# A change to a kernel

A Trainium2 kernel in Tile for eight cores. Each change is traced through the code before it is run; then its result is given, and at the end why.

## The inputs

From the reference program:

~~~python
kernel_name = 'mk_adaln_d1_jaxref_r4_47b42b'
~~~

The reference program's inputs, by name, type and shape, before any split over the cores:

~~~text
L0_attn_input_: bfloat16 [4, 512, 512]
L0_attn_in_proj_w: bfloat16 [3136, 512]
L0_attn_conv1d_weight: bfloat16 [2048, 1, 4]
L0_attn_conv1d_bias: bfloat16 [2048]
L0_attn_z_bias: bfloat16 [1024]
L0_attn_D: bfloat16 [64]
L0_attn_out_proj_w: bfloat16 [512, 1024]
L0_ffn_weight: bfloat16 [512, 512]
L0_ffn_bias: bfloat16 [512]
L0_c: bfloat16 [4, 512]
L0_wmod: bfloat16 [512, 3072]
~~~

## The kernel

This version passes the check below.

~~~python
import numpy as np
import ml_dtypes
import concourse.bass as bass
import concourse.tile as tile
from concourse import mybir
from concourse.libnrt import ArmIdentity
from concourse.kernels.custom_comms.operand import get_peer_info
F32 = mybir.dt.float32
BF = mybir.dt.bfloat16
AF = mybir.ActivationFunctionType
OP = mybir.AluOpType
ET = mybir.EngineType
NARMS = 128
BIG = 1.0e30
def input_shard_spec():
    ab = ("core_a", "core_b")
    return {
        "L0_attn_input_": (ab, None, None),
        "L0_c": (ab, None),
    }
I32 = mybir.dt.int32
def _consts():
    bf = ml_dtypes.bfloat16
    i = np.arange(128)
    same = (i[:, None] // 64) == (i[None, :] // 64)
    tri = ((i[:, None] <= i[None, :]) & same).astype(np.float32)
    striu = ((i[:, None] > i[None, :]) & same).astype(np.float32)
    ind = np.zeros((128, 2, 128), np.float32)
    ind[:64, 0, :] = 1.0
    ind[64:, 1, :] = 1.0
    f32c = np.concatenate([tri, striu, ind.reshape(128, 256)], axis=1)
    ohe = np.zeros((64, 4, 128), np.float32)
    for g in range(4):
        for m in range(128):
            ohe[(m // 16) * 4 + g, g, m] = -1.0
            ohe[32 + (m // 16) * 4 + g, g, m] = -1.0
    roh = np.zeros((16, 8, 64), np.float32)
    for r in range(16):
        roh[r, r % 8, :] = 1.0
    lc = np.zeros((68, 2, 64), np.float32)
    for k in range(64):
        lc[k, :, k + 1:] = 0.0
        for z in range(64):
            if z > k:
                lc[k, :, z] = -BIG
    for cp in range(2):
        for hl in range(2):
            lc[64 + cp * 2 + hl, cp, :] = -1.0
    return f32c, ohe.reshape(64, 512).astype(bf), roh.reshape(16, 512).astype(bf), lc.reshape(68, 128).astype(bf)
def kernel(tc, ins, outs):
    nc = tc.nc
    x_d = ins["L0_attn_input_"]
    w_d = ins["L0_attn_in_proj_w"]
    cw_d = ins["L0_attn_conv1d_weight"]
    cb_d = ins["L0_attn_conv1d_bias"]
    zb_d = ins["L0_attn_z_bias"]
    D_d = ins["L0_attn_D"]
    wo_d = ins["L0_attn_out_proj_w"]
    wf_d = ins["L0_ffn_weight"]
    fb_d = ins["L0_ffn_bias"]
    c_d = ins["L0_c"]
    wm_d = ins["L0_wmod"]
    out_d = outs[0]
    f32c_np, ohe_np, roh_np, lc_np = _consts()
    f32c_d = nc.inline_tensor(f32c_np)
    ohe_d = nc.inline_tensor(ohe_np)
    roh_d = nc.inline_tensor(roh_np)
    lc_d = nc.inline_tensor(lc_np)
    scr = nc.dram_tensor("s_scr", (64, 512), BF)
    par_s = nc.sync.partition_id() % 2
    par_g = nc.gpsimd.partition_id() % 2
    par_p = nc.tensor.partition_id() % 2
    ds = bass.ds
    arms = [ArmIdentity(k, n=NARMS) for k in range(NARMS)]
    by_logical = {a.logical: a for a in arms}
    groups = [list(range(8))]
    def peer(arm, r):
        base = arm.logical - arm.logical % 8
        return get_peer_info(arm.pa, by_logical[base + r].pa)
    from contextlib import ExitStack
    with ExitStack() as es:
        sb = es.enter_context(tc.sbuf_pool(name="sb", bufs=1))
        wk = es.enter_context(tc.sbuf_pool(name="wk", bufs=2))
        ps = es.enter_context(tc.psum_pool(name="ps", bufs=8))
        rg = sb.tile([128, 2, 4, 128], BF, name="rg")
        fin = sb.tile([128, 8, 2, 512], BF, name="fin")
        cc = es.enter_context(tc.collective(replica_groups=groups, shared_outs=[rg[:], fin[:]], sems=4))
        es.enter_context(tc.manual_schedule(engines={ET.PE, ET.Activation, ET.DVE, ET.SP}))
        def pf(name):
            return ps.tile([128, 512], F32, name=name, tag="b")
        def pb(name):
            return ps.tile([128, 1024], BF, name=name, tag="b")
        V, A, G = nc.vector, nc.scalar, nc.gpsimd
        x = sb.tile([128, 4, 512], BF, name="x", tag="m_x")
        x_v = x_d[0].rearrange("(t p) d -> p t d", p=128)
        cT = sb.tile([128, 4], BF, name="cT")
        A.dma_start(out=cT[:], in_=c_d[0].rearrange("(k p) -> p k", p=128))
        nc.sync.dma_start(out=x[:, 0:2], in_=x_v[:, 0:2])
        nc.sync.dma_start(out=x[:, 2:4], in_=x_v[:, 2:4])
        wn = sb.tile([128, 12, 512], BF, name="wn", tag="m_wn")
        wdt = sb.tile([32, 512], BF, name="wdt")
        def wload(dst, base, blocks, step):
            nc.sync.dma_start(
                out=dst,
                in_=w_d[ds(base + par_s * step, blocks * 128), :].rearrange("(b p) d -> p b d", p=128),
            )
        wload(wn[:, 4:6, :], 1024, 2, 256)
        wload(wn[:, 6:8, :], 1536, 2, 256)
        nc.sync.dma_start(out=wdt[:], in_=w_d[ds(3072 + par_s * 32, 32), :])
        wm1 = sb.tile([128, 4, 1024], BF, name="wm1", tag="m_w1")
        wm_v = wm_d.rearrange("(k p) e -> p k e", p=128)
        nc.sync.dma_start(out=wm1[:, 0:2], in_=wm_v[:, 0:2, 0:1024])
        nc.sync.dma_start(out=wm1[:, 2:4], in_=wm_v[:, 2:4, 0:1024])
        wload(wn[:, 0:4, :], 0, 4, 512)
        f32c = sb.tile([128, 512], F32, name="f32c")
        nc.sync.dma_start(out=f32c[:], in_=f32c_d[:, :])
        tri = f32c[:, 0:128]
        striu = f32c[:, 128:256]
        wload(wn[:, 8:12, :], 2048, 4, 512)
        R = sb.tile([84, 16, 512], BF, name="R")
        L = sb.tile([84, 16, 128], BF, name="L")
        nc.sync.dma_start(out=R[68:84], in_=roh_d[:, :].unsqueeze(1).to_broadcast([16, 16, 512]))
        nc.sync.dma_start(out=L[0:68], in_=lc_d[:, :].unsqueeze(1).to_broadcast([68, 16, 128]))
        ohe_t = sb.tile([64, 4, 128], BF, name="ohe")
        nc.sync.dma_start(out=ohe_t[:].rearrange("p g m -> p (g m)"), in_=ohe_d[:, :])
        cw = sb.tile([128, 8, 4], BF, name="cw")
        cbt = sb.tile([128, 8], BF, name="cbt")
        zbt = sb.tile([128, 4], BF, name="zbt")
        ident = sb.tile([128, 128], BF, name="ident")
        G.memset(ident[:], 1.0)
        G.affine_select(out=ident[:], in_=ident[:], pattern=[[-1, 128]], compare_op=OP.is_equal,
                        fill=0.0, base=0, channel_multiplier=1)
        regions = ((4, 2, 1024, 256), (6, 2, 1536, 256), (0, 4, 0, 512))
        for (o, n, base, step) in regions:
            G.dma_start(out=cw[:, o:o + n, :],
                        in_=cw_d[ds(base + par_g * step, n * 128), 0, :].rearrange("(b p) k -> p b k", p=128))
        for (o, n, base, step) in regions:
            G.dma_start(out=cbt[:, o:o + n],
                        in_=cb_d[ds(base + par_g * step, n * 128)].rearrange("(b p) -> p b", p=128))
        G.dma_start(out=zbt[:], in_=zb_d[ds(par_g * 512, 512)].rearrange("(b p) -> p b", p=128))
        Db = sb.tile([128, 32], BF, name="Db")
        G.dma_start(out=Db[:], in_=D_d[ds(par_g * 32, 32)].partition_broadcast(128))
        fbt = sb.tile([128, 4], BF, name="fbt")
        G.dma_start(out=fbt[:], in_=fb_d[:].rearrange("(b p) -> p b", p=128))
        raw = sb.tile([128, 8, 515], BF, name="raw")
        G.memset(raw[:, :, 0:3], 0.0)
        dg = sb.tile([128, 32, 128], BF, name="dg")
        for (o, n) in ((4, 4), (0, 4)):
            G.affine_select(
                out=dg[:, o * 4:(o + n) * 4, :],
                in_=cw[:, o:o + n, :].rearrange("p b k -> p (b k)").unsqueeze(2).to_broadcast([128, n * 4, 128]),
                pattern=[[0, n * 4], [-1, 128]], compare_op=OP.is_equal, fill=0.0, base=0,
                channel_multiplier=1,
            )
        cbf = sb.tile([128, 8], F32, name="cbf")
        G.tensor_copy(out=cbf[:], in_=cbt[:])
        zbf = sb.tile([128, 4], F32, name="zbf")
        G.tensor_copy(out=zbf[:], in_=zbt[:])
        Xp = sb.tile([128, 4, 16, 64], BF, name="Xp")
        G.memset(Xp[:], 0.0)
        won = sb.tile([128, 2, 4, 512], BF, name="won")
        wo_v = wo_d.rearrange("(b p) e -> p b e", p=128)
        nc.sync.dma_start(out=won[:, 0], in_=wo_v[:, :, ds(par_s * 512, 512)])
        nc.sync.dma_start(out=won[:, 1], in_=wo_v[:, :, ds((1 - par_s) * 512, 512)])
        wm2 = sb.tile([128, 4, 2048], BF, name="wm2")
        nc.sync.dma_start(out=wm2[:], in_=wm_v[:, :, 1024:3072])
        wfn = sb.tile([128, 4, 512], BF, name="wfn")
        nc.sync.dma_start(out=wfn[:], in_=wf_d.rearrange("(b p) e -> p b e", p=128))
        xm = sb.tile([128, 2, 512], BF, name="xm")
        for r in range(2):
            nc.sync.dma_start(out=xm[:, r, :], in_=x_d[0, ds(r * 256 + par_s * 128, 128), :])
        scT = sb.tile([128, 4], BF, name="scT")
        A.activation(out=scT[:], in_=cT[:], func=AF.Silu)
        V.tensor_copy(out=R[0:64].rearrange("k a (h s) -> k (a h) s", s=64),
                      in_=ident[0:64, 0:64].unsqueeze(1).to_broadcast([64, 128, 64]))
        def rsqrt(var, n, nm):
            v = sb.tile([128, n], F32, name="rv" + nm)
            y = sb.tile([128, n], F32, name="ry" + nm)
            t = sb.tile([128, n], F32, name="rt" + nm)
            yi = sb.tile([128, n], I32, name="ri" + nm)
            V.tensor_scalar(out=v[:], in0=var, scalar1=1e-5, scalar2=None, op0=OP.add)
            V.tensor_scalar(out=yi[:], in0=v[:].bitcast(I32), scalar1=1, scalar2=None, op0=OP.arith_shift_right)
            V.tensor_scalar(out=yi[:], in0=yi[:], scalar1=-1.0, scalar2=float(0x5F3759DF), op0=OP.mult, op1=OP.add)
            g = yi[:].bitcast(F32)
            for it in range(2):
                V.tensor_tensor(out=t[:], in0=g, in1=g, op=OP.mult)
                V.scalar_tensor_tensor(out=t[:], in0=t[:], scalar=-0.5, in1=v[:], op0=OP.mult, op1=OP.mult)
                V.scalar_tensor_tensor(out=y[:], in0=t[:], scalar=1.5, in1=g, op0=OP.add, op1=OP.mult)
                g = y[:]
            return y
        st1 = sb.tile([128, 4, 6], F32, name="st1")
        mv1 = sb.tile([128, 4, 2], F32, name="mv1")
        for t in range(4):
            V.bn_stats(out=st1[:, t, :], in_=x[:, t, :])
        for t in range(4):
            V.bn_aggr(out=mv1[:, t, :], in_=st1[:, t, :])
        rs1 = rsqrt(mv1[:, :, 1], 4, "a")
        nm1 = sb.tile([128, 4], F32, name="nm1")
        V.scalar_tensor_tensor(out=nm1[:], in0=mv1[:, :, 0], scalar=-1.0, in1=rs1[:], op0=OP.mult, op1=OP.mult)
        xn = sb.tile([128, 4, 512], BF, name="xn", tag="m_xn")
        for t in (0, 1, 2):
            V.tensor_scalar(out=xn[:, t, :], in0=x[:, t, :], scalar1=rs1[:, t:t + 1], scalar2=nm1[:, t:t + 1],
                            op0=OP.mult, op1=OP.add)
        def evac(eng, out, in_):
            if eng is A:
                A.copy(out=out, in_=in_)
            else:
                V.tensor_copy(out=out, in_=in_)
        WT = sb.tile([128, 4, 1536], BF, name="WT")
        wtd = sb.tile([128, 4, 32], BF, name="wtd")
        def wtrans(bp, eng):
            tps = pb("wtps")
            v = tps[:].rearrange("p (b k q) -> p b k q", b=2, k=4)
            for b2 in range(2):
                for k in range(4):
                    nc.tensor.transpose(v[:, b2, k, :], wn[:, bp * 2 + b2, k * 128:(k + 1) * 128], ident[:])
            evac(eng, WT[:, :, bp * 256:(bp + 1) * 256].rearrange("p k (b q) -> p b k q", b=2), v)
        wtrans(2, A)
        wtrans(3, A)
        tpd = pb("wtps")
        vd = tpd[:, 0:128].rearrange("p (k q) -> p k q", k=4)
        for k in range(4):
            nc.tensor.transpose(vd[:, k, :], wdt[:, k * 128:(k + 1) * 128], ident[0:32, 0:32])
        A.copy(out=wtd[:], in_=vd)
        A.activation(out=xn[:, 3, :], in_=x[:, 3, :], func=AF.Identity, scale=rs1[:, 3:4], bias=nm1[:, 3:4])
        hv = []
        for tp in range(2):
            tps = pb("hps")
            v = tps[:].rearrange("p (t k q) -> p t k q", t=2, k=4)
            hv.append(v)
            for t2 in range(2):
                for k in range(4):
                    nc.tensor.transpose(v[:, t2, k, :], xn[:, tp * 2 + t2, k * 128:(k + 1) * 128], ident[:])
        mps = pf("mps")
        for k in range(4):
            for j in range(8):
                nc.tensor.matmul(mps[:, j:j + 1], lhsT=wm1[:, k, j * 128:(j + 1) * 128], rhs=scT[:, k:k + 1],
                                 start=(k == 0 and j == 0), stop=(k == 3), skip_group_check=True)
        mod1 = sb.tile([128, 8], F32, name="mod1")
        V.tensor_copy(out=mod1[:, 0:4], in_=mps[:, 0:4])
        V.tensor_scalar(out=mod1[:, 4:8], in0=mps[:, 4:8], scalar1=1.0, scalar2=None, op0=OP.add)
        hT = sb.tile([128, 4, 512], BF, name="hT", tag="m_h")
        for k in range(4):
            for tp in range(2):
                o = hT[:, k, tp * 256:(tp + 1) * 256].rearrange("p (t q) -> p t q", t=2)
                if tp == 1 and k in (1, 3):
                    A.activation(out=o, in_=hv[tp][:, :, k, :], func=AF.Identity, scale=mod1[:, 4 + k:5 + k],
                                 bias=mod1[:, k:k + 1])
                else:
                    V.tensor_scalar(out=o, in0=hv[tp][:, :, k, :], scalar1=mod1[:, 4 + k:5 + k],
                                    scalar2=mod1[:, k:k + 1], op0=OP.mult, op1=OP.add)
        dps = pf("dps")
        dpv = dps[:, 0:128].rearrange("p (t h) -> p t h", t=4)
        for t in range(4):
            for k in range(4):
                nc.tensor.matmul(dpv[:, t, :], lhsT=hT[:, k, t * 128:(t + 1) * 128], rhs=wtd[:, k, :],
                                 start=(k == 0), stop=(k == 3))
        dt = sb.tile([128, 4, 32], F32, name="dt")
        dtf = dt[:].rearrange("p t h -> p (t h)")
        A.activation(out=dtf, in_=dps[:, 0:128], func=AF.Softplus)
        cv = sb.tile([128, 8, 512], BF, name="cv")
        zs = sb.tile([128, 4, 512], BF, name="zs")
        bs = cv[:, 4:6, :]
        cs = cv[:, 6:8, :]
        def proj(e, eng):
            p1 = pf("p1")
            for k in range(4):
                nc.tensor.matmul(p1[:], lhsT=WT[:, k, e * 128:(e + 1) * 128], rhs=hT[:, k, :], start=(k == 0), stop=(k == 3))
            if e < 8:
                evac(eng, raw[:, e, 3:515], p1[:])
            else:
                A.activation(out=zs[:, e - 8, :], in_=p1[:], func=AF.Silu, bias=zbf[:, e - 8:e - 7])
        def conv(e):
            p2 = pf("p2")
            for k in range(4):
                nc.tensor.matmul(p2[:], lhsT=dg[:, e * 4 + k, :], rhs=raw[:, e, k:k + 512], start=(k == 0), stop=(k == 3))
            A.activation(out=cv[:, e, :], in_=p2[:], func=AF.Silu, bias=cbf[:, e:e + 1])
        dt2 = sb.tile([128, 4, 2, 8, 4], F32, name="dt2")
        ST = sb.tile([64, 512], BF, name="ST")
        dec = sb.tile([128, 2, 4, 2, 8], F32, name="dec")
        decs = sb.tile([128, 4, 32], F32, name="decs")
        rdt = sb.tile([128, 4, 32], F32, name="rdt")
        def cums():
            for a in range(2):
                V.tensor_copy(out=dt2[:, :, a], in_=dt[:].rearrange("p t (g h) -> p t h g", g=4))
            sps = pf("sps")
            for t in range(4):
                nc.tensor.matmul(sps[0:64, t * 128:(t + 1) * 128],
                                 lhsT=dt2[:, t].rearrange("p a h g -> p (a h g)"), rhs=tri, start=True, stop=True)
            V.tensor_copy(out=ST[:], in_=sps[0:64, :])
            V.tensor_tensor(out=ST[32:64, :], in0=sps[32:64, :], in1=ST[32:64, :], op=OP.subtract)
            nc.sync.dma_start(out=scr[:, :], in_=ST[:])
            nc.sync.dma_start(out=L[68:84].rearrange("p a z -> p (a z)"),
                              in_=scr[:, :].rearrange("(a g) t -> a (g t)", g=4))
            for hl in range(2):
                for cp in range(2):
                    row = 64 + cp * 2 + hl
                    nc.sync.dma_start(
                        out=R[row:row + 1, :, :].rearrange("o a (h s) -> o a h s", s=64),
                        in_=bass.AP(tensor=scr, offset=hl * 16384 + cp * 64, ap=[[16384, 1], [128, 16], [2048, 8], [1, 64]]))
        tps_ = []
        def totals():
            tp_ = pf("tot")
            tps_.append(tp_)
            tv = tp_[:, 0:256].rearrange("p (c n) -> p c n", c=2)
            for cp in range(2):
                nc.tensor.matmul(tv[:, cp, :], lhsT=f32c[:, 256 + cp * 128:384 + cp * 128], rhs=dtf, start=True, stop=True)
            nc.tensor.matmul(tp_[:, 256:384], lhsT=striu, rhs=dtf, start=True, stop=True)
            for g2 in range(2):
                for cp in range(2):
                    src = tv[g2 * 64:(g2 + 1) * 64, cp, :].rearrange("p (t a b h) -> p t a b h", t=4, a=2, b=2)
                    A.activation(out=dec[g2 * 64:(g2 + 1) * 64, cp], in_=src[:, :, :, g2, :], func=AF.Exp, scale=-1.0)
            A.activation(out=decs[:].rearrange("p t h -> p (t h)"), in_=tp_[:, 256:384], func=AF.Exp, scale=-1.0)
            V.reciprocal(out=rdt[:], in_=dt[:])
            V.tensor_tensor(out=rdt[:], in0=rdt[:], in1=Db[:].unsqueeze(1).to_broadcast([128, 4, 32]), op=OP.mult)
        EX = sb.tile([128, 3, 4, 512], BF, name="EX", tag="m_wn")
        E = EX[:, 0]
        Xs = EX[:, 1]
        Xd = EX[:, 2]
        Bt = sb.tile([128, 4, 256], BF, name="Bt")
        def xb(t):
            xp = pb("xp")
            for j in range(6):
                nc.tensor.transpose(xp[:, j * 128:(j + 1) * 128], cv[:, j, t * 128:(t + 1) * 128], ident[:])
            xv = xp[:, 0:512].rearrange("p (h q) -> p h q", q=16)
            xq = xp[:, 0:512].rearrange("p (h a q) -> p h a q", a=2, q=16)
            pq = Xp[:, t].rearrange("p h (b q) -> p h b q", q=16)
            A.copy(out=pq[:, :, 0:4:3, :], in_=xq)
            A.copy(out=Bt[:, t, :], in_=xp[:, 512:768])
            V.tensor_tensor(out=Xs[:, t, :].rearrange("p (h q) -> p h q", q=16), in0=xv,
                            in1=decs[:, t, :].unsqueeze(2).to_broadcast([128, 32, 16]), op=OP.mult)
            G.tensor_tensor(out=Xd[:, t, :].rearrange("p (h a q) -> p h a q", a=2, q=16), in0=pq[:, :, 0:4:3, :],
                            in1=rdt[:, t, :].rearrange("p (h a) -> p h a", a=2).unsqueeze(3).to_broadcast([128, 16, 2, 16]),
                            op=OP.mult)
        Gs = sb.tile([128, 4, 4, 64], BF, name="Gs")
        def gmat():
            gp = [pf("gp") for _ in range(2)]
            for t in range(4):
                for cp in range(2):
                    tk = slice(t * 128 + cp * 64, t * 128 + cp * 64 + 64)
                    for a in range(2):
                        for g2 in range(2):
                            o = (t * 2 + a) * 64
                            nc.tensor.matmul(gp[g2][cp * 64:(cp + 1) * 64, o:o + 64],
                                             lhsT=bs[g2 * 64:(g2 + 1) * 64, a, tk], rhs=cs[g2 * 64:(g2 + 1) * 64, a, tk],
                                             start=True, stop=True)
            for g2 in range(2):
                V.tensor_copy(out=Gs[:].rearrange("p t (a b) s -> p t a b s", b=2)[:, :, :, g2, :],
                              in_=gp[g2][:].rearrange("p (t a s) -> p t a s", t=4, a=2))
        proj(4, V)
        proj(5, V)
        conv(4)
        proj(6, V)
        cums()
        conv(5)
        wtrans(0, V)
        proj(7, V)
        totals()
        conv(6)
        wtrans(1, V)
        conv(7)
        proj(0, A)
        proj(1, A)
        conv(0)
        proj(2, A)
        conv(1)
        gmat()
        proj(3, A)
        conv(2)
        wtrans(4, V)
        conv(3)
        wtrans(5, V)
        proj(8, A)
        proj(9, A)
        xb(0)
        proj(10, A)
        xb(1)
        proj(11, A)
        xb(2)
        xb(3)
        def expand():
            for g in range(4):
                ep = pf("ep")
                nc.tensor.matmul(ep[:], lhsT=ohe_t[:, g, :], rhs=ST[:], start=True, stop=True)
                A.activation(out=E[:, g, :], in_=ep[:], func=AF.Exp)
        mod2 = sb.tile([128, 16], F32, name="mod2")
        ab2 = sb.tile([128, 16], F32, name="ab2")
        sg2 = sb.tile([128, 16], F32, name="sg2")
        gfb = sb.tile([128, 4], BF, name="gfb")
        am = sb.tile([128, 4], F32, name="am")
        agb = sb.tile([128, 4], F32, name="agb")
        sg = sb.tile([128, 4, 512], BF, name="sg", tag="m_xn")
        bw = sb.tile([128, 4, 512], BF, name="bw", tag="m_x")
        WoT = sb.tile([128, 8, 512], BF, name="WoT", tag="m_w1")
        bwT = sb.tile([128, 4, 512], BF, name="bwT")
        def mods2():
            mps2 = pf("mps2")
            for k in range(4):
                for j in range(16):
                    nc.tensor.matmul(mps2[:, j:j + 1], lhsT=wm2[:, k, j * 128:(j + 1) * 128], rhs=scT[:, k:k + 1],
                                     start=(k == 0 and j == 0), stop=(k == 3), skip_group_check=True)
            V.tensor_copy(out=mod2[:], in_=mps2[:, 0:16])
            G.tensor_scalar(out=sg2[:], in0=mod2[:], scalar1=0.0, scalar2=2.0, op0=OP.is_ge, op1=OP.mult)
            G.tensor_scalar(out=sg2[:], in0=sg2[:], scalar1=1.0, scalar2=None, op0=OP.subtract)
            G.tensor_tensor(out=ab2[:], in0=mod2[:], in1=sg2[:], op=OP.mult)
            G.tensor_scalar(out=ab2[:], in0=ab2[:], scalar1=0.25, scalar2=None, op0=OP.max)
            G.tensor_tensor(out=ab2[:], in0=ab2[:], in1=sg2[:], op=OP.mult)
            G.tensor_scalar(out=mod2[:, 8:12], in0=mod2[:, 8:12], scalar1=1.0, scalar2=None, op0=OP.add)
            for b in range(4):
                G.tensor_scalar(out=won[:, :, b, :], in0=won[:, :, b, :], scalar1=ab2[:, b:b + 1], scalar2=None, op0=OP.mult)
            G.tensor_tensor(out=gfb[:], in0=ab2[:, 12:16], in1=fbt[:], op=OP.mult)
            G.tensor_scalar(out=sg[:], in0=wfn[:], scalar1=0.0, scalar2=0.5, op0=OP.is_ge, op1=OP.subtract)
            G.tensor_tensor(out=agb[:], in0=am[:], in1=ab2[:, 12:16], op=OP.mult)
            G.tensor_scalar(out=agb[:], in0=agb[:], scalar1=1.0 / 256.0, scalar2=None, op0=OP.mult)
            for b in range(4):
                G.tensor_scalar(out=bw[:, b, :], in0=sg[:, b, :], scalar1=agb[:, b:b + 1], scalar2=None, op0=OP.mult)
        def absmean():
            for b in range(4):
                V.tensor_reduce(out=am[:, b:b + 1], in_=wfn[:, b, :], axis=mybir.AxisListType.X,
                                op=OP.add, apply_absolute_value=True)
        def wo_trans(i, eng):
            tps = pb("wtps")
            v = tps[:].rearrange("p (j q) -> p j q", j=2)
            for j2 in range(2):
                j = i * 2 + j2
                for b in range(4):
                    nc.tensor.transpose(v[:, j2, b * 128:(b + 1) * 128],
                                        won[:, j // 4, b, (j % 4) * 128:(j % 4 + 1) * 128], ident[:])
            evac(eng, WoT[:, i * 2:i * 2 + 2, :], v)
        def bw_trans(i, eng):
            tps = pb("wtps")
            v = tps[:].rearrange("p (j q) -> p j q", j=2)
            for j2 in range(2):
                for b in range(4):
                    nc.tensor.transpose(v[:, j2, b * 128:(b + 1) * 128],
                                        bw[:, b, (i * 2 + j2) * 128:(i * 2 + j2 + 1) * 128], ident[:])
            evac(eng, bwT[:, i * 2:i * 2 + 2, :], v)
        gt = sb.tile([128, 4, 4, 128], BF, name="gt", tag="m_h")
        oc = sb.tile([128, 2, 512], BF, name="oc")
        S = [sb.tile([128, 2, 128], BF, name=f"S{c}") for c in range(8)]
        G.memset(S[0][:], 0.0)
        Ms = {}
        def delta(t):
            M = wk.tile([128, 4, 8, 64], BF, name="M")
            Ms[t] = M
            for g in range(4):
                dl = pf("dl")
                nc.tensor.matmul(dl[:], lhsT=L[:, g * 4 + t, :], rhs=R[:, g * 4 + t, :], start=True, stop=True)
                eL = wk.tile([128, 8, 64], BF, name="eL")
                A.activation(out=eL[:].rearrange("p h s -> p (h s)"), in_=dl[:], func=AF.Exp)
                V.tensor_tensor(out=M[:, g], in0=eL[:],
                                in1=Gs[:, t, g, :].unsqueeze(1).to_broadcast([128, 8, 64]), op=OP.mult)
        def states(t):
            for cp in range(2):
                c = 2 * t + cp
                if c < 7:
                    sp = pf("sp")
                    spv = sp[:, 0:256].rearrange("p (a q) -> p a q", a=2)
                    for g in range(4):
                        g2, a = g % 2, g // 2
                        nc.tensor.matmul(spv[g2 * 64:(g2 + 1) * 64, a, :],
                                         lhsT=Bt[cp * 64:(cp + 1) * 64, t, g * 64:(g + 1) * 64],
                                         rhs=Xs[cp * 64:(cp + 1) * 64, t, g * 128:(g + 1) * 128],
                                         start=True, stop=True)
                    tm = wk.tile([128, 2, 128], F32, name="tm")
                    V.tensor_tensor(
                        out=tm[:].rearrange("p a (h q) -> p (a h) q", q=16),
                        in0=S[c][:].rearrange("p a (h q) -> p (a h) q", q=16),
                        in1=dec[:, cp, t].rearrange("p a h -> p (a h)").unsqueeze(2).to_broadcast([128, 16, 16]),
                        op=OP.mult)
                    V.tensor_tensor(out=S[c + 1][:], in0=tm[:], in1=spv, op=OP.add)
        def outs_(t):
            M = Ms[t]
            yd = [pf("yd") for _ in range(2)]
            for cp in range(2):
                for g in range(4):
                    nc.tensor.matmul(yd[cp][:, g * 64:(g + 1) * 64], lhsT=Xd[:, t, g * 128:(g + 1) * 128],
                                     rhs=ident[:, cp * 64:(cp + 1) * 64], start=(g == 0), stop=False, skip_group_check=True)
            for g in range(4):
                for a in range(2):
                    for j in range(4):
                        h = g * 8 + j * 2 + a
                        for cp in range(2):
                            nc.tensor.matmul(
                                yd[cp][32 * j:32 * j + 32, g * 64:(g + 1) * 64],
                                lhsT=Xp[cp * 64:(cp + 1) * 64, t, h // 2, a * 32:a * 32 + 32],
                                rhs=M[cp * 64:(cp + 1) * 64, g, j * 2 + a, :],
                                start=False, stop=(g == 3 and a == 1), skip_group_check=True)
            yo = [pf("yo") for _ in range(2)]
            for cp in range(2):
                c = 2 * t + cp
                tk = slice(c * 64, c * 64 + 64)
                for g in range(4):
                    g2, a = g % 2, g // 2
                    o = (cp * 2 + a) * 64
                    nc.tensor.matmul(yo[g2][:, o:o + 64], lhsT=S[c][g2 * 64:(g2 + 1) * 64, a, :],
                                     rhs=cs[g2 * 64:(g2 + 1) * 64, a, tk], start=True, stop=True)
            t1 = wk.tile([128, 4, 2, 64], F32, name="t1")
            t2 = wk.tile([128, 4, 128], BF, name="t2")
            for g2 in range(2):
                V.tensor_tensor(
                    out=t1[:].rearrange("p (a b) c s -> p a b c s", b=2)[:, :, g2],
                    in0=yo[g2][:, 0:256].rearrange("p (c a s) -> p a c s", c=2, a=2),
                    in1=E[:, g2::2, t * 128:(t + 1) * 128].rearrange("p a (c s) -> p a c s", c=2),
                    op=OP.mult)
            for cp in range(2):
                V.tensor_tensor(out=t2[:, :, cp * 64:(cp + 1) * 64], in0=t1[:, :, cp, :],
                                in1=yd[cp][:, 0:256].rearrange("p (g s) -> p g s", g=4), op=OP.add)
            V.tensor_tensor(out=gt[:, t], in0=t2[:], in1=zs[:, :, t * 128:(t + 1) * 128], op=OP.mult)
        def exchange(r):
            for arm in tc.SwitchCoreId([ET.Pool], n=NARMS):
                me = arm.logical % 8
                p = peer(arm, me ^ 1)
                cc.remote_dma(rg[:, r], gt[:, 2 * r + 1 - me % 2], remote_sem=cc.sems[r],
                              pid=p.peer_pid, routing_id=p.peer_routing_id, dma_engine_mask=p.peer_dma_mask)
            cc.wait_inc(cc.sems[r], 16, acquire=[rg[:, r]])
        ops = {}
        def outproj(r, part):
            if part == 0:
                ops[r] = pf("op")
                nc.tensor.matmul(ops[r][:], lhsT=ident[:], rhs=xm[:, r, :], start=True, stop=False, skip_group_check=True)
                for j in range(4):
                    nc.tensor.matmul(ops[r][:], lhsT=gt[:, ds(par_p + 2 * r, 1), j, :].rearrange("p a q -> p (a q)"),
                                     rhs=WoT[:, j, :], start=False, stop=False, skip_group_check=True)
            else:
                for j in range(4):
                    nc.tensor.matmul(ops[r][:], lhsT=rg[:, r, j, :], rhs=WoT[:, 4 + j, :], start=False, stop=True,
                                     skip_group_check=True)
        def tail(r):
            op = ops[r]
            st = sb.tile([128, 6], F32, name=f"st2{r}")
            mv = sb.tile([128, 2], F32, name=f"mv2{r}")
            V.bn_stats(out=st[:], in_=op[:])
            V.bn_aggr(out=mv[:], in_=st[:])
            rs = rsqrt(mv[:, 1:2], 1, f"t{r}")
            nm = sb.tile([128, 1], F32, name=f"nm2{r}")
            V.scalar_tensor_tensor(out=nm[:], in0=mv[:, 0:1], scalar=-1.0, in1=rs[:], op0=OP.mult, op1=OP.mult)
            x2 = wk.tile([128, 512], BF, name="x2")
            V.tensor_scalar(out=x2[:, 0:256], in0=op[:, 0:256], scalar1=rs[:], scalar2=nm[:], op0=OP.mult, op1=OP.add)
            A.activation(out=x2[:, 256:512], in_=op[:, 256:512], func=AF.Identity, scale=rs[:], bias=nm[:])
            hp = pb("hp2")
            for k in range(4):
                nc.tensor.transpose(hp[:, k * 128:(k + 1) * 128], x2[:, k * 128:(k + 1) * 128], ident[:])
            h2 = wk.tile([128, 4, 128], BF, name="h2")
            for k in range(4):
                if k < 2:
                    V.tensor_scalar(out=h2[:, k, :], in0=hp[:, k * 128:(k + 1) * 128], scalar1=mod2[:, 8 + k:9 + k],
                                    scalar2=mod2[:, 4 + k:5 + k], op0=OP.mult, op1=OP.add)
                else:
                    A.activation(out=h2[:, k, :], in_=hp[:, k * 128:(k + 1) * 128], func=AF.Identity,
                                 scale=mod2[:, 8 + k:9 + k], bias=mod2[:, 4 + k:5 + k])
            for b in range(4):
                nc.tensor.matmul(op[:, b * 128:(b + 1) * 128], lhsT=gfb[:, b:b + 1].to_broadcast([128, 128]),
                                 rhs=ident[:], start=False, stop=False, skip_group_check=True)
            for k in range(4):
                nc.tensor.matmul(op[:], lhsT=h2[:, k, :], rhs=bwT[:, k, :], start=False, stop=True, skip_group_check=True)
            V.tensor_copy(out=oc[:, r, 0:256], in_=op[:, 0:256])
            A.copy(out=oc[:, r, 256:512], in_=op[:, 256:512])
        out_v = out_d.rearrange("b (r q p) e -> r q p b e", r=2, q=2, p=128)
        def gather(r):
            for arm in tc.SwitchCoreId([ET.Pool, ET.SP], n=NARMS):
                me = arm.logical % 8
                if me == 0:
                    nc.sync.dma_start(out=out_v[r, 0, :, 0, :], in_=oc[:, r, :])
                    cc.wait_inc(cc.sems[2 + r], 80, acquire=[fin[:, :, r, :]])
                    nc.sync.dma_start(out=out_v[r, 1, :, :, :], in_=fin[:, 1::2, r, :])
                    nc.sync.dma_start(out=out_v[r, 0, :, 1:4, :], in_=fin[:, 2::2, r, :])
                else:
                    p = peer(arm, 0)
                    cc.remote_dma(fin[:, me, r, :], oc[:, r, :], remote_sem=cc.sems[2 + r],
                                  pid=p.peer_pid, routing_id=p.peer_routing_id, dma_engine_mask=p.peer_dma_mask)
        expand()
        delta(0)
        states(0)
        absmean()
        mods2()
        delta(1)
        outs_(0)
        states(1)
        delta(2)
        outs_(1)
        exchange(0)
        for i in range(4):
            wo_trans(i, A if i % 2 else V)
        states(2)
        delta(3)
        for i in range(2):
            bw_trans(i, A)
        outs_(2)
        outproj(0, 0)
        outproj(0, 1)
        states(3)
        tail(0)
        outs_(3)
        gather(0)
        exchange(1)
        outproj(1, 0)
        outproj(1, 1)
        tail(1)
        gather(1)
~~~

## The check

Each version is built for the chip and then run in the instruction-level simulator with its race detector on. The run must end, and the outputs must be finite and agree with the reference within bounds. A version can fail by a data race, a semaphore race, a deadlock, NaN or inf, wrong values, a read of memory that it has not written, or a refusal by the build. The simulator fills memory that was never written with NaN and refuses most reads of bytes that still belong to an earlier tile. Tile gives a tile its slot at its first write; tiles of one tag take their slots in the order in which the code first writes them, while other ready work may be reordered; a deadlock over slots is found when the kernel is built.

## Change 1, to the kernel above

~~~diff
--- before.py
+++ after.py
@@ -81,6 +81,7 @@
     with ExitStack() as es:
         sb = es.enter_context(tc.sbuf_pool(name="sb", bufs=1))
         wk = es.enter_context(tc.sbuf_pool(name="wk", bufs=2))
+        ek = es.enter_context(tc.sbuf_pool(name="ek", bufs=4))
         ps = es.enter_context(tc.psum_pool(name="ps", bufs=8))
         rg = sb.tile([128, 2, 4, 128], BF, name="rg")
         fin = sb.tile([128, 8, 2, 512], BF, name="fin")
@@ -104,13 +105,13 @@
                 out=dst,
                 in_=w_d[ds(base + par_s * step, blocks * 128), :].rearrange("(b p) d -> p b d", p=128),
             )
-        wload(wn[:, 4:6, :], 1024, 2, 256)
-        wload(wn[:, 6:8, :], 1536, 2, 256)
-        nc.sync.dma_start(out=wdt[:], in_=w_d[ds(3072 + par_s * 32, 32), :])
         wm1 = sb.tile([128, 4, 1024], BF, name="wm1", tag="m_w1")
         wm_v = wm_d.rearrange("(k p) e -> p k e", p=128)
         nc.sync.dma_start(out=wm1[:, 0:2], in_=wm_v[:, 0:2, 0:1024])
         nc.sync.dma_start(out=wm1[:, 2:4], in_=wm_v[:, 2:4, 0:1024])
+        wload(wn[:, 4:6, :], 1024, 2, 256)
+        nc.sync.dma_start(out=wdt[:], in_=w_d[ds(3072 + par_s * 32, 32), :])
+        wload(wn[:, 6:8, :], 1536, 2, 256)
         wload(wn[:, 0:4, :], 0, 4, 512)
         f32c = sb.tile([128, 512], F32, name="f32c")
         nc.sync.dma_start(out=f32c[:], in_=f32c_d[:, :])
@@ -154,53 +155,52 @@
             )
         cbf = sb.tile([128, 8], F32, name="cbf")
         G.tensor_copy(out=cbf[:], in_=cbt[:])
+        cwf = sb.tile([128, 8, 4], F32, name="cwf")
+        G.tensor_copy(out=cwf[:], in_=cw[:])
+        half = sb.tile([128, 4], F32, name="half")
+        G.memset(half[:], -0.5)
         zbf = sb.tile([128, 4], F32, name="zbf")
         G.tensor_copy(out=zbf[:], in_=zbt[:])
         Xp = sb.tile([128, 4, 16, 64], BF, name="Xp")
         G.memset(Xp[:], 0.0)
+        wfn = sb.tile([128, 4, 512], BF, name="wfn")
+        nc.sync.dma_start(out=wfn[:], in_=wf_d.rearrange("(b p) e -> p b e", p=128))
+        wm2 = sb.tile([128, 4, 2048], BF, name="wm2")
+        nc.sync.dma_start(out=wm2[:], in_=wm_v[:, :, 1024:3072])
         won = sb.tile([128, 2, 4, 512], BF, name="won")
         wo_v = wo_d.rearrange("(b p) e -> p b e", p=128)
         nc.sync.dma_start(out=won[:, 0], in_=wo_v[:, :, ds(par_s * 512, 512)])
         nc.sync.dma_start(out=won[:, 1], in_=wo_v[:, :, ds((1 - par_s) * 512, 512)])
-        wm2 = sb.tile([128, 4, 2048], BF, name="wm2")
-        nc.sync.dma_start(out=wm2[:], in_=wm_v[:, :, 1024:3072])
-        wfn = sb.tile([128, 4, 512], BF, name="wfn")
-        nc.sync.dma_start(out=wfn[:], in_=wf_d.rearrange("(b p) e -> p b e", p=128))
         xm = sb.tile([128, 2, 512], BF, name="xm")
         for r in range(2):
             nc.sync.dma_start(out=xm[:, r, :], in_=x_d[0, ds(r * 256 + par_s * 128, 128), :])
         scT = sb.tile([128, 4], BF, name="scT")
         A.activation(out=scT[:], in_=cT[:], func=AF.Silu)
-        V.tensor_copy(out=R[0:64].rearrange("k a (h s) -> k (a h) s", s=64),
-                      in_=ident[0:64, 0:64].unsqueeze(1).to_broadcast([64, 128, 64]))
-        def rsqrt(var, n, nm):
-            v = sb.tile([128, n], F32, name="rv" + nm)
+        def rsqrt(mv, n, nm):
             y = sb.tile([128, n], F32, name="ry" + nm)
-            t = sb.tile([128, n], F32, name="rt" + nm)
-            yi = sb.tile([128, n], I32, name="ri" + nm)
-            V.tensor_scalar(out=v[:], in0=var, scalar1=1e-5, scalar2=None, op0=OP.add)
-            V.tensor_scalar(out=yi[:], in0=v[:].bitcast(I32), scalar1=1, scalar2=None, op0=OP.arith_shift_right)
-            V.tensor_scalar(out=yi[:], in0=yi[:], scalar1=-1.0, scalar2=float(0x5F3759DF), op0=OP.mult, op1=OP.add)
-            g = yi[:].bitcast(F32)
-            for it in range(2):
-                V.tensor_tensor(out=t[:], in0=g, in1=g, op=OP.mult)
-                V.scalar_tensor_tensor(out=t[:], in0=t[:], scalar=-0.5, in1=v[:], op0=OP.mult, op1=OP.mult)
-                V.scalar_tensor_tensor(out=y[:], in0=t[:], scalar=1.5, in1=g, op0=OP.add, op1=OP.mult)
-                g = y[:]
-            return y
+            m = sb.tile([128, n], F32, name="rm" + nm)
+            G.tensor_scalar(out=y[:], in0=mv[:, :, 1], scalar1=1e-5, scalar2=None, op0=OP.add)
+            G.tensor_tensor(out=y[:], in0=y[:], in1=half[:, 0:n], op=OP.pow)
+            G.tensor_scalar(out=m[:], in0=mv[:, :, 0], scalar1=-1.0, scalar2=None, op0=OP.mult)
+            G.tensor_tensor(out=m[:], in0=m[:], in1=y[:], op=OP.mult)
+            return y, m
+        def warm(n):
+            junk = pf("junk")
+            for _ in range(n):
+                nc.tensor.matmul(junk[:, 0:128], lhsT=ident[:], rhs=ident[:], start=True, stop=True)
         st1 = sb.tile([128, 4, 6], F32, name="st1")
         mv1 = sb.tile([128, 4, 2], F32, name="mv1")
         for t in range(4):
             V.bn_stats(out=st1[:, t, :], in_=x[:, t, :])
         for t in range(4):
             V.bn_aggr(out=mv1[:, t, :], in_=st1[:, t, :])
-        rs1 = rsqrt(mv1[:, :, 1], 4, "a")
-        nm1 = sb.tile([128, 4], F32, name="nm1")
-        V.scalar_tensor_tensor(out=nm1[:], in0=mv1[:, :, 0], scalar=-1.0, in1=rs1[:], op0=OP.mult, op1=OP.mult)
+        rs1, nm1 = rsqrt(mv1, 4, "a")
         xn = sb.tile([128, 4, 512], BF, name="xn", tag="m_xn")
-        for t in (0, 1, 2):
-            V.tensor_scalar(out=xn[:, t, :], in0=x[:, t, :], scalar1=rs1[:, t:t + 1], scalar2=nm1[:, t:t + 1],
-                            op0=OP.mult, op1=OP.add)
+        for t in (0, 1):
+            V.tensor_scalar(out=xn[:, t, :], in0=x[:, t, :], scalar1=mv1[:, t, 0:1], scalar2=rs1[:, t:t + 1],
+                            op0=OP.subtract, op1=OP.mult)
+        for t in (2, 3):
+            A.activation(out=xn[:, t, :], in_=x[:, t, :], func=AF.Identity, scale=rs1[:, t:t + 1], bias=nm1[:, t:t + 1])
         def evac(eng, out, in_):
             if eng is A:
                 A.copy(out=out, in_=in_)
@@ -215,14 +215,13 @@
                 for k in range(4):
                     nc.tensor.transpose(v[:, b2, k, :], wn[:, bp * 2 + b2, k * 128:(k + 1) * 128], ident[:])
             evac(eng, WT[:, :, bp * 256:(bp + 1) * 256].rearrange("p k (b q) -> p b k q", b=2), v)
-        wtrans(2, A)
-        wtrans(3, A)
-        tpd = pb("wtps")
-        vd = tpd[:, 0:128].rearrange("p (k q) -> p k q", k=4)
-        for k in range(4):
-            nc.tensor.transpose(vd[:, k, :], wdt[:, k * 128:(k + 1) * 128], ident[0:32, 0:32])
-        A.copy(out=wtd[:], in_=vd)
-        A.activation(out=xn[:, 3, :], in_=x[:, 3, :], func=AF.Identity, scale=rs1[:, 3:4], bias=nm1[:, 3:4])
+        def wdt_trans():
+            tpd = pb("wtps")
+            vd = tpd[:, 0:128].rearrange("p (k q) -> p k q", k=4)
+            for k in range(4):
+                nc.tensor.transpose(vd[:, k, :], wdt[:, k * 128:(k + 1) * 128], ident[0:32, 0:32])
+            A.copy(out=wtd[:], in_=vd)
+        warm(48)
         hv = []
         for tp in range(2):
             tps = pb("hps")
@@ -231,6 +230,7 @@
             for t2 in range(2):
                 for k in range(4):
                     nc.tensor.transpose(v[:, t2, k, :], xn[:, tp * 2 + t2, k * 128:(k + 1) * 128], ident[:])
+        warm(12)
         mps = pf("mps")
         for k in range(4):
             for j in range(8):
@@ -243,12 +243,15 @@
         for k in range(4):
             for tp in range(2):
                 o = hT[:, k, tp * 256:(tp + 1) * 256].rearrange("p (t q) -> p t q", t=2)
-                if tp == 1 and k in (1, 3):
+                if tp == 1 and k < 3:
                     A.activation(out=o, in_=hv[tp][:, :, k, :], func=AF.Identity, scale=mod1[:, 4 + k:5 + k],
                                  bias=mod1[:, k:k + 1])
                 else:
                     V.tensor_scalar(out=o, in0=hv[tp][:, :, k, :], scalar1=mod1[:, 4 + k:5 + k],
                                     scalar2=mod1[:, k:k + 1], op0=OP.mult, op1=OP.add)
+        wtrans(2, V)
+        wdt_trans()
+        wtrans(3, A)
         dps = pf("dps")
         dpv = dps[:, 0:128].rearrange("p (t h) -> p t h", t=4)
         for t in range(4):
@@ -258,19 +261,31 @@
         dt = sb.tile([128, 4, 32], F32, name="dt")
         dtf = dt[:].rearrange("p t h -> p (t h)")
         A.activation(out=dtf, in_=dps[:, 0:128], func=AF.Softplus)
+        VCONV = (5, 7, 1, 3)
+        vacc = {}
         cv = sb.tile([128, 8, 512], BF, name="cv")
         zs = sb.tile([128, 4, 512], BF, name="zs")
         bs = cv[:, 4:6, :]
         cs = cv[:, 6:8, :]
-        def proj(e, eng):
+        def proj(e):
             p1 = pf("p1")
             for k in range(4):
                 nc.tensor.matmul(p1[:], lhsT=WT[:, k, e * 128:(e + 1) * 128], rhs=hT[:, k, :], start=(k == 0), stop=(k == 3))
-            if e < 8:
-                evac(eng, raw[:, e, 3:515], p1[:])
+            if e >= 8:
+                A.activation(out=zs[:, e - 8, :], in_=p1[:], func=AF.Silu, bias=zbf[:, e - 8:e - 7])
+            elif e in VCONV:
+                acc = wk.tile([128, 512], F32, name="acc")
+                A.activation(out=acc[:], in_=p1[:], func=AF.Identity, scale=cwf[:, e, 3:4], bias=cbf[:, e:e + 1])
+                for d in (1, 2, 3):
+                    V.scalar_tensor_tensor(out=acc[:, d:512], in0=p1[:, 0:512 - d], scalar=cwf[:, e, 3 - d:4 - d],
+                                           in1=acc[:, d:512], op0=OP.mult, op1=OP.add)
+                vacc[e] = acc
             else:
-                A.activation(out=zs[:, e - 8, :], in_=p1[:], func=AF.Silu, bias=zbf[:, e - 8:e - 7])
+                A.copy(out=raw[:, e, 3:515], in_=p1[:])
         def conv(e):
+            if e in VCONV:
+                A.activation(out=cv[:, e, :], in_=vacc[e][:], func=AF.Silu)
+                return
             p2 = pf("p2")
             for k in range(4):
                 nc.tensor.matmul(p2[:], lhsT=dg[:, e * 4 + k, :], rhs=raw[:, e, k:k + 512], start=(k == 0), stop=(k == 3))
@@ -347,35 +362,37 @@
             for g2 in range(2):
                 V.tensor_copy(out=Gs[:].rearrange("p t (a b) s -> p t a b s", b=2)[:, :, :, g2, :],
                               in_=gp[g2][:].rearrange("p (t a s) -> p t a s", t=4, a=2))
-        proj(4, V)
-        proj(5, V)
+        proj(4)
+        proj(5)
+        totals()
+        proj(6)
+        cums()
         conv(4)
-        proj(6, V)
-        cums()
+        wtrans(0, V)
+        proj(7)
         conv(5)
-        wtrans(0, V)
-        proj(7, V)
-        totals()
         conv(6)
+        V.tensor_copy(out=R[0:64].rearrange("k a (h s) -> k (a h) s", s=64),
+                      in_=ident[0:64, 0:64].unsqueeze(1).to_broadcast([64, 128, 64]))
+        proj(0)
+        proj(1)
+        conv(7)
+        conv(0)
         wtrans(1, V)
-        conv(7)
-        proj(0, A)
-        proj(1, A)
-        conv(0)
-        proj(2, A)
+        proj(2)
+        proj(3)
         conv(1)
         gmat()
-        proj(3, A)
         conv(2)
-        wtrans(4, V)
+        wtrans(4, A)
+        wtrans(5, V)
+        proj(8)
         conv(3)
-        wtrans(5, V)
-        proj(8, A)
-        proj(9, A)
+        proj(9)
         xb(0)
-        proj(10, A)
+        proj(10)
         xb(1)
-        proj(11, A)
+        proj(11)
         xb(2)
         xb(3)
         def expand():
@@ -406,18 +423,19 @@
             G.tensor_scalar(out=ab2[:], in0=ab2[:], scalar1=0.25, scalar2=None, op0=OP.max)
             G.tensor_tensor(out=ab2[:], in0=ab2[:], in1=sg2[:], op=OP.mult)
             G.tensor_scalar(out=mod2[:, 8:12], in0=mod2[:, 8:12], scalar1=1.0, scalar2=None, op0=OP.add)
-            for b in range(4):
-                G.tensor_scalar(out=won[:, :, b, :], in0=won[:, :, b, :], scalar1=ab2[:, b:b + 1], scalar2=None, op0=OP.mult)
             G.tensor_tensor(out=gfb[:], in0=ab2[:, 12:16], in1=fbt[:], op=OP.mult)
-            G.tensor_scalar(out=sg[:], in0=wfn[:], scalar1=0.0, scalar2=0.5, op0=OP.is_ge, op1=OP.subtract)
             G.tensor_tensor(out=agb[:], in0=am[:], in1=ab2[:, 12:16], op=OP.mult)
             G.tensor_scalar(out=agb[:], in0=agb[:], scalar1=1.0 / 256.0, scalar2=None, op0=OP.mult)
+        def wscale():
             for b in range(4):
-                G.tensor_scalar(out=bw[:, b, :], in0=sg[:, b, :], scalar1=agb[:, b:b + 1], scalar2=None, op0=OP.mult)
+                V.tensor_scalar(out=won[:, :, b, :], in0=won[:, :, b, :], scalar1=ab2[:, b:b + 1], scalar2=None, op0=OP.mult)
+            for b in range(4):
+                V.tensor_scalar(out=bw[:, b, :], in0=sg[:, b, :], scalar1=agb[:, b:b + 1], scalar2=None, op0=OP.mult)
         def absmean():
             for b in range(4):
                 V.tensor_reduce(out=am[:, b:b + 1], in_=wfn[:, b, :], axis=mybir.AxisListType.X,
                                 op=OP.add, apply_absolute_value=True)
+            V.tensor_scalar(out=sg[:], in0=wfn[:], scalar1=0.0, scalar2=0.5, op0=OP.is_ge, op1=OP.subtract)
         def wo_trans(i, eng):
             tps = pb("wtps")
             v = tps[:].rearrange("p (j q) -> p j q", j=2)
@@ -446,9 +464,9 @@
             for g in range(4):
                 dl = pf("dl")
                 nc.tensor.matmul(dl[:], lhsT=L[:, g * 4 + t, :], rhs=R[:, g * 4 + t, :], start=True, stop=True)
-                eL = wk.tile([128, 8, 64], BF, name="eL")
+                eL = ek.tile([128, 8, 64], BF, name="eL")
                 A.activation(out=eL[:].rearrange("p h s -> p (h s)"), in_=dl[:], func=AF.Exp)
-                V.tensor_tensor(out=M[:, g], in0=eL[:],
+                (G if g == 1 else V).tensor_tensor(out=M[:, g], in0=eL[:],
                                 in1=Gs[:, t, g, :].unsqueeze(1).to_broadcast([128, 8, 64]), op=OP.mult)
         def states(t):
             for cp in range(2):
@@ -532,11 +550,9 @@
             mv = sb.tile([128, 2], F32, name=f"mv2{r}")
             V.bn_stats(out=st[:], in_=op[:])
             V.bn_aggr(out=mv[:], in_=st[:])
-            rs = rsqrt(mv[:, 1:2], 1, f"t{r}")
-            nm = sb.tile([128, 1], F32, name=f"nm2{r}")
-            V.scalar_tensor_tensor(out=nm[:], in0=mv[:, 0:1], scalar=-1.0, in1=rs[:], op0=OP.mult, op1=OP.mult)
+            rs, nm = rsqrt(mv[:].unsqueeze(1), 1, f"t{r}")
             x2 = wk.tile([128, 512], BF, name="x2")
-            V.tensor_scalar(out=x2[:, 0:256], in0=op[:, 0:256], scalar1=rs[:], scalar2=nm[:], op0=OP.mult, op1=OP.add)
+            V.tensor_scalar(out=x2[:, 0:256], in0=op[:, 0:256], scalar1=mv[:, 0:1], scalar2=rs[:], op0=OP.subtract, op1=OP.mult)
             A.activation(out=x2[:, 256:512], in_=op[:, 256:512], func=AF.Identity, scale=rs[:], bias=nm[:])
             hp = pb("hp2")
             for k in range(4):
@@ -569,32 +585,33 @@
                     p = peer(arm, 0)
                     cc.remote_dma(fin[:, me, r, :], oc[:, r, :], remote_sem=cc.sems[2 + r],
                                   pid=p.peer_pid, routing_id=p.peer_routing_id, dma_engine_mask=p.peer_dma_mask)
+        mods2()
         expand()
         delta(0)
+        absmean()
         states(0)
-        absmean()
-        mods2()
         delta(1)
+        states(1)
         outs_(0)
-        states(1)
         delta(2)
+        wscale()
         outs_(1)
         exchange(0)
+        states(2)
+        states(3)
+        delta(3)
+        outs_(2)
+        outs_(3)
+        exchange(1)
         for i in range(4):
-            wo_trans(i, A if i % 2 else V)
-        states(2)
-        delta(3)
+            wo_trans(i, A)
         for i in range(2):
             bw_trans(i, A)
-        outs_(2)
         outproj(0, 0)
         outproj(0, 1)
-        states(3)
+        outproj(1, 0)
         tail(0)
-        outs_(3)
         gather(0)
-        exchange(1)
-        outproj(1, 0)
         outproj(1, 1)
         tail(1)
         gather(1)
~~~

### Trace

1. Hunks in order.
- New pool `ek`, bufs=4.
- SP load order: `wm1` goes before `wn[:, 4:6]`, `wdt`, `wn[:, 6:8]`.
- New `cwf` and `half`; `wfn` and `wm2` are loaded ahead of `won`; the `R[0:64]` copy leaves its early place; `rsqrt` is rewritten on Pool with `OP.pow`; new `warm` writes PSUM tag "b".
- `xn` is now split DVE (t 0, 1) and ACT (t 2, 3).
- `wdt_trans` becomes a function; `warm(48)`, `warm(12)`; `wtrans(2)`, `wdt_trans`, `wtrans(3)` follow the `hT` writes.
- `proj`/`conv`: tiles 5, 7, 1, 3 convolve on DVE in `acc` (pool `wk`, bufs=2).
- The middle call list is reordered, with the `R[0:64]` copy placed after `conv(6)`.
- `mods2` loses the `won`, `sg` and `bw` instructions; new `wscale` on DVE; `sg` moves into `absmean`.
- `eL` moves to `ek`; the g == 1 product goes to Pool.
- `tail` uses the new `rsqrt`.
- The final call list is reordered: `mods2()` first, `absmean()` after `delta(0)`, `wscale()` after `delta(2)`, both exchanges before the output projections.

2. Space. Growth: `acc` 512 × 4 × 2 = 4096 bytes; `eL` goes from 2 to 4 slots of 1024, +2048; `cwf` 128 and `half` 16. The large tiles, adding tags once, come to about 203,300 bytes: `fin`, `R` and `wm2` 16,384 each, `WT` and the `m_wn` slot 12,288 each, and so on down to the `wk` pairs. The usable limit is about 208 KiB = 212,992 bytes. Small statistics tiles add perhaps 2 to 3 KB. The margin stays above 5 KiB, so no refusal for space follows.

3. Load reorder. Does any reader lose its writer? `wtrans(2)` reads `wn[:, 4:6]` and `wtrans(3)` reads `wn[:, 6:8]`; both loads still precede them. `wdt_trans()` reads `wdt`, loaded earlier. `mps` reads `wm1`, loaded earlier. `wtd`, written by `A.copy(out=wtd[:], in_=vd)`, comes before the `dps` matmuls. Closed.

4. `rsqrt`. `mv` is `mv1` of shape [128, 4, 2], or `mv[:].unsqueeze(1)` of shape [128, 1, 2]; `mv[:, :, 1]` gives [128, n] either way. `half` is -0.5, written by `G.memset` before, on SBUF; all Pool operands are SBUF, so the ban on Pool touching PSUM is kept. (var + 1e-5)^-0.5 and -mean × that are the same quantities as before, and (x - mean) × rs equals x × rs + nm. Whether Pool has `pow` the Trainium skill does not say; no printed line shows a refusal.

5. `warm`. Each matmul writes `junk[:, 0:128]` with start=True; `ident` is written by Pool before. One slot of eight per call, never read. Both `hv` tiles, `junk` and `mps` hold at most a few of eight banks. `wtrans(2, V)` comes after the `hT` reads that release `hv`. Closed.

6. DVE convolution. For e = 5 ACT sets acc = p1 × w[3] + bias; d = 1 adds p1[0:511] × w[2] into acc[1:512]; d = 3 adds p1[0:509] × w[0] into acc[3:512]. The old path read `raw[:, e, k:k+512]` with three zeros in front, so tap k sees x[s + k - 3]; d = 3 - k agrees. ACT and DVE both read the p1 bank, but the DVE instruction also reads `acc`, which ACT writes, so they are ordered.

7. `acc` slots. The first writes run 5, 7, 1, 3. acc5 takes slot 0, acc7 slot 1; acc1 needs slot 0, freed by `conv(5)`, which stands before `proj(1)`. acc3 needs slot 1, freed by `conv(7)`, which stands before `proj(3)`. `conv(1)` and `conv(3)` follow their projections. Each wait points backwards, so no cycle forms here.

8. Middle list. `totals()` reads `dt` and `Db`, both written before. `cums()` writes R rows 64 to 67 while the later copy writes rows 0 to 63: disjoint. `gmat()` reads `cv` 4 to 7, all convolved by `conv(7)`. `xb(0)` writes `EX` in tag m_wn after `wtrans(5, V)`, the last reader of `wn`, and reads `decs` and `rdt` from `totals()`. Closed.

9. `delta`. `eL` and `M` are SBUF and `Gs` is SBUF, so Pool may take g == 1. `M` has two slots: delta(2) needs M0, last read by `outs_(0)`, which stands before; delta(3) needs M1, read by `outs_(1)`, before. Closed.

10. `mods2` split. Who writes each input at the new place of the call? `mod2` and `sg2` are written inside it; `fbt` came by DMA. Remaining in it is `G.tensor_tensor(out=agb[:], in0=am[:], in1=ab2[:, 12:16], op=OP.mult)`. The only writer of `am` is `V.tensor_reduce(out=am[:, b:b + 1], in_=wfn[:, b, :], ...)` in `absmean()`. Before the change the list had `absmean()` then `mods2()`. Now it reads `mods2()`, `expand()`, `delta(0)`, `absmean()`. Can a dependency pull the reduce in front? Dependencies are recorded in the order in which code issues instructions: at the read, `am` has no earlier write, so there is no read-after-write edge. The later reduces get at most a write-after-read edge, which orders them after the Pool read. Pool is outside the manual-schedule set, but that does not create the missing edge.

11. What is in `am` there? It is a tile of pool `sb` with its own name as tag, [128, 4] float32, with no write anywhere above. A tile receives its slot at its first write, so at this read it has none, and no bytes of its own were ever written. The read is thus of unwritten memory on every schedule. If executed, it would put NaN into `agb`, and from there through `wscale` into `bw`, `bwT` and `op`; the unwritten read is met before that.

12. Rest of the list. `wscale()` reads `sg`, written in `absmean()`, `ab2` and `agb` from `mods2()`, and writes `won` before `wo_trans` reads it. `states(3)` runs before `outs_(2)`, and each S[c] is its own tile. `exchange(1)` sends gt slots 2 and 3, written by `outs_(2)` and `outs_(3)` before it. `op` 0 and 1 hold two PSUM slots through `tail(0)`; six remain for `hp2`. Every core runs exchange 0 and then 1, on separate semaphores. No second fault is seen.

13. Ranking. The certain fault is the read of `am` in `mods2()` before `absmean()` writes it; it needs no timing. The NaN that would follow is secondary, and a build refusal over the tile without a slot would be another face of the same read. Forecast: the check stops at a read of memory never written.

Verdict before the run: it reads memory that it has not written, or goes out of bounds (chance of passing: 3 in 100).

### Result

The version read memory that it had not written, or went out of bounds.

~~~text
concourse.bass_interp.WorkerFailure: Worker process crashed during simulation: 1 (exit code 1), 2 (exit code 1), 3 (exit code 1), 4 (exit code 1), 5 (exit code 1), 6 (exit code 1), 7 (exit code 1), 8 (exit code 1)
Worker 1 raised RuntimeError: Attempt to read data for sbuf tensor am_660 (id: 63) accessed memory that's uninitialized
(The other workers' errors are in this exception's `raised`, and on stderr.)
~~~

## Trying a fix

Steps 10 and 11 found this fault: `am_660` in worker 1's line is the tile `am`, read for `agb` in `mods2()` before `absmean()` writes it. The repair moves both `agb` instructions behind the reduces; `absmean()` keeps its new place, where `ab2` is already written.

~~~diff
--- before.py
+++ after.py
@@ -425,6 +425,4 @@
             G.tensor_scalar(out=mod2[:, 8:12], in0=mod2[:, 8:12], scalar1=1.0, scalar2=None, op0=OP.add)
             G.tensor_tensor(out=gfb[:], in0=ab2[:, 12:16], in1=fbt[:], op=OP.mult)
-            G.tensor_tensor(out=agb[:], in0=am[:], in1=ab2[:, 12:16], op=OP.mult)
-            G.tensor_scalar(out=agb[:], in0=agb[:], scalar1=1.0 / 256.0, scalar2=None, op0=OP.mult)
         def wscale():
             for b in range(4):
@@ -437,4 +435,6 @@
                                 op=OP.add, apply_absolute_value=True)
             V.tensor_scalar(out=sg[:], in0=wfn[:], scalar1=0.0, scalar2=0.5, op0=OP.is_ge, op1=OP.subtract)
+            G.tensor_tensor(out=agb[:], in0=am[:], in1=ab2[:, 12:16], op=OP.mult)
+            G.tensor_scalar(out=agb[:], in0=agb[:], scalar1=1.0 / 256.0, scalar2=None, op0=OP.mult)
         def wo_trans(i, eng):
             tps = pb("wtps")
~~~

The four reduces now write all of `am` before the Pool read, `mods2()` has written `ab2`, and `wscale()` reads `agb` later. No tile or byte is added, and no wait points forwards. What remains is a fault that the early stop hid, in the second half of the list: the reordered exchanges, the PSUM slots or the new `tail`. None was found on recount, so passing is likely. Chance of passing: 86 in 100.

The patched version passed the check.

The patch cures the fault: `agb` is now computed from sums that the reduces have written, and the passing check, the only run of the patched version, which was not run on a chip, bears that out. It gives up only the early place of the two `agb` instructions, which now wait for `absmean()`; all else of the change stays. The head of `wscale()`, before the `bw` loop, was another place for them.

## Why change 1 failed

Dependencies come from the order in which the code issues accesses: a read traced before every write of its tile has no writer to wait for, and later writes cannot supply it. The check's text refuses such a read. The original kernel was protected by calling `absmean()` directly before `mods2()`.

On a chip (not run) nothing in the code would put the absolute sums into `am` first, so `agb`, and through `wscale()` `bw` and the output, would be computed from whatever bytes lay there. That is harm, not only an objection of the checker.

The trace in hindsight. Step 10 decided it, by finding the sole writer of `am` and comparing the two call orders; step 11 turned that into an unwritten read on every schedule.

Step 6 holds: each DVE instruction reads `acc`, which ACT writes, and that one edge also orders the ACT and DVE reads of the p1 bank. Step 11's "so at this read it has none" did not show as a refusal by the build: the build passed, and the simulator met the read in a tile that it could name. The byte counts of step 2 recount: 4096, 2048, 128 and 16 bytes.

Step 4 rested on `pow` being accepted on Pool; the patched version, which keeps `rsqrt`, settles that for the check. Step 2's total of "about 203,300 bytes" was stated without the full addition; the run got past the build, so space did not fail.

To carry over. When a change reorders calls to helper functions that share tiles through closure, list for each helper the tiles it reads and confirm that the instruction writing each one is issued earlier, here the reduces in `absmean()` before the `agb` product.
